# A change to a kernel

A Trainium2 kernel in Tile. Each change is traced through the code before it is run; then its result is given, and at the end why.

## The inputs

The reference program's inputs, by name, type and shape:

~~~text
x: float32 [16, 192, 64, 64]
L0_conv_ln1_w: float32 [192]
L0_conv_ln1_b: float32 [192]
L0_conv_in_proj_w: float32 [384, 192]
L0_conv_in_proj_b: float32 [384]
L0_conv_dw_k: float32 [192, 1, 3, 3]
L0_conv_le_k: float32 [192, 1, 3, 3]
L0_conv_decay_logits: float32 [4, 192]
L0_conv_mix_logits: float32 [4, 192]
L0_conv_input_scale: float32 [4, 192]
L0_conv_bn_w: float32 [192]
L0_conv_bn_b: float32 [192]
L0_conv_out_proj_w: float32 [192, 192]
L0_conv_out_proj_b: float32 [192]
L0_conv_ln2_w: float32 [192]
L0_conv_ln2_b: float32 [192]
L0_conv_fc1_w: float32 [768, 192]
L0_conv_fc1_b: float32 [768]
L0_conv_fc2_w: float32 [192, 768]
L0_conv_fc2_b: float32 [192]
L1_conv_w1: float32 [48, 192]
L1_conv_gamma: float32 [48]
L1_conv_beta: float32 [48]
L1_conv_running_mean: float32 [48]
L1_conv_running_var: float32 [48]
L1_conv_w2: float32 [1728, 48]
L1_conv_b2: float32 [1728]
L1_conv_bias: float32 [192]
~~~

## The kernel

This version passes the check below.

~~~python
from contextlib import ExitStack
import concourse.bass as bass
import concourse.tile as tile
from concourse import mybir
from concourse.masks import make_identity
from concourse._compat import with_exitstack
F32 = mybir.dt.float32
AF = mybir.ActivationFunctionType
ALU = mybir.AluOpType
AX = mybir.AxisListType
PSUM = bass.MemoryType.PSUM
C = 192
HW = 64
NPIX = HW * HW
RW = HW + 2
CH = 512
CR = CH // HW
NCH = NPIX // CH
GR = 2 * CR
NG = HW // GR
NFC = 6
RED = 48
NTAP = 4
GC = 8
NCG = C // GC
BR = 16
NB = HW // BR
AR = CR // 2
PARTS = ((1, 6), (6, 12), (12, 18), (18, NCG))
(LN1W, LN1B, INB, GTB, DW, LE, DEC, MIX, ISC, BNW, BNB, OUTB, LN2W, LN2B, FC2B, BIAS, B2) = (
    0, 1, 2, 3, 4, 13, 22, 26, 30, 34, 35, 36, 37, 38, 39, 40, 41)
NPRM = 50
@with_exitstack
def conv_block_kernel(ctx: ExitStack, tc: tile.TileContext, x, prm, w_in, w_out, w_fc1, b_fc1, w_fc2, w1, bn1, w2, out):
    nc = tc.nc
    n_img_all = x.shape[0]
    n_pairs = n_img_all // 2
    n_half = n_img_all // 2
    xv = x.rearrange("b c h w -> b c (h w)")
    ov = out.rearrange("b c h w -> b c (h w)")
    HALF = (slice(0, 64), slice(64, 128))
    ORDER = {mybir.EngineType.PE, mybir.EngineType.DVE, mybir.EngineType.Activation, mybir.EngineType.SP,
             mybir.EngineType.Pool}
    def stt(o, in0, scalar, in1, **kw):
        nc.vector.scalar_tensor_tensor(o, in0, scalar, in1, ALU.mult, ALU.add, **kw)
    def load_cls3(dst, src):
        v = src.rearrange("(t p) n -> p t n", p=64)
        nc.sync.dma_start(dst[0:64], v)
        nc.sync.dma_start(dst[64:128], v)
    cp = ctx.enter_context(tc.tile_pool(name="const", bufs=1))
    dram = ctx.enter_context(tc.tile_pool(name="dram", bufs=1, space=bass.MemoryType.DRAM))
    GE = 2 * GC * BR
    pg_d = [dram.tile([n_half, NB, 2 * HW, (hi - lo) * GE], F32, tag=f"pg_d{i}", name=f"pg_d{i}")
            for i, (lo, hi) in enumerate(PARTS)]
    mixed_d = dram.tile([n_half, NB, 2 * HW, NCG, GC * BR], F32, tag="mixed_d", name="mixed_d")
    dv_d = dram.tile([NCG, 3, 128, GC], F32, tag="dv_d", name="dv_d")
    lv_d = dram.tile([NCG, 2, 5, 128, GC // 2], F32, tag="lv_d", name="lv_d")
    pt3 = cp.tile([128, 3, NPRM], F32, tag="pt3", name="pt3")
    eps5 = cp.tile([128, 1], F32, tag="eps5", name="eps5")
    eps6 = cp.tile([128, 1], F32, tag="eps6", name="eps6")
    k2 = ctx.enter_context(tc.tile_pool(name="k2", bufs=1))
    wo = k2.tile([128, C], F32, tag="wo", name="wo")
    wo2 = k2.tile([128, 3, 128], F32, tag="wo2", name="wo2")
    wf1 = k2.tile([128, 3, NFC * 128], F32, tag="wf1", name="wf1")
    wf2 = k2.tile([128, NFC, C], F32, tag="wf2", name="wf2")
    bf1 = k2.tile([128, NFC], F32, tag="bf1", name="bf1")
    w1t = k2.tile([128, 3, RED], F32, tag="w1t", name="w1t")
    w2t = k2.tile([RED, NTAP, C], F32, tag="w2t", name="w2t")
    b1 = k2.tile([RED, 4], F32, tag="b1", name="b1")
    s1 = k2.tile([RED, 1], F32, tag="s1", name="s1")
    pv = k2.tile([128, 2, NPRM], F32, tag="pv", name="pv")
    mean_bd = k2.tile([128, 128], F32, tag="mean_bd", name="mean_bd")
    def load_weights(k):
        if k == 0:
            for q in HALF:
                nc.gpsimd.memset(mean_bd[q, q], 1.0 / C)
            nc.sync.dma_start(wo, w_out[0:128])
            for q in HALF:
                nc.sync.dma_start(wo2[q, :, q], w_out[128:C].rearrange("k (t m) -> k t m", m=64))
        elif k == 1:
            load_cls3(wf1, w_fc1)
        elif k == 2:
            nc.sync.dma_start(wf2, w_fc2.rearrange("(m p) c -> p m c", p=128))
        elif k == 3:
            nc.sync.dma_start(bf1, b_fc1)
            load_cls3(w1t, w1)
            nc.sync.dma_start(w2t, w2[:, 0:NTAP, :])
        else:
            nc.sync.dma_start(b1, bn1)
            nc.sync.dma_start(pv[:, 0], prm[0:128])
            for q in HALF:
                nc.sync.dma_start(pv[q, 1], prm[128:C])
    def finish_weights(k, pb):
        if k == 0:
            nc.scalar.activation(s1, b1[:, 3:4], AF.Sqrt, bias=eps5[0:RED])
            nc.vector.reciprocal(s1, s1)
            nc.vector.tensor_mul(s1, s1, b1[:, 0:1])
            for m in range(NFC):
                for t in range(3):
                    nc.tensor.matmul(pb[:, m:m + 1], wf1[0:64, t, 128 * m:128 * m + 128],
                                     pt3[0:64, t, LN2B:LN2B + 1], start=(t == 0), stop=(t == 2))
            nc.vector.tensor_add(bf1, bf1, pb[:, 0:NFC])
        else:
            nc.vector.tensor_scalar_mul(wf1[:, k - 1], wf1[:, k - 1], pt3[:, k - 1, LN2W:LN2W + 1])
    n_blk = n_half * NB
    NPG = n_blk * GE
    lowp = ctx.enter_context(tc.tile_pool(name="low", bufs=1))
    low = lowp.tile([128, NPG + 5 * HW * (GC // 2)], F32, tag="low", name="low")
    pg_even = low[:, 0:NPG].rearrange("p (n k c j) -> p n k c j", k=2, c=GC, j=BR)
    lm_even = low[:, NPG:].rearrange("p (k m c) -> p k m c", k=5, m=HW)
    tiles3 = lambda a: a.rearrange("p (t n) -> p t n", t=3)
    y_low = low[:, 0:6 * CH].rearrange("p (t w e) -> p t w e", t=3, w=2)
    x2s = [tiles3(low[:, (6 + 3 * i) * CH:(9 + 3 * i) * CH]) for i in range(2)]
    mxs = [tiles3(low[:, (12 + 3 * i) * CH:(15 + 3 * i) * CH]) for i in range(2)]
    early = ExitStack()
    ce = early.enter_context(tc.tile_pool(name="early", bufs=1))
    ident = ce.tile([128, 128], F32, tag="ident", name="ident")
    ones = ce.tile([128, 128], F32, tag="ones", name="ones")
    bias_g = ce.tile([128, C], F32, tag="bias_g", name="bias_g")
    dec_b = ce.tile([128, 2, C // 2], F32, tag="dec_b", name="dec_b")
    bias_q = ce.tile([128, 3, C // 2], F32, tag="bias_q", name="bias_q")
    stats = ce.tile([128, C, 6], F32, tag="stats", name="stats")
    mask = ce.tile([128, 2, 1, HW], F32, tag="mask", name="mask")
    dev = ce.tile([128, 2, C], F32, tag="dev", name="dev")
    mats = [{"dm": ce.tile([128, 3, HW, GC], F32, tag=f"dm{i}", name=f"dm{i}")} for i in range(2)]
    mats[0]["lm"] = lm_even
    bn_sc = cp.tile([128, 2], F32, tag="bn_sc", name="bn_sc")
    bn_bi = cp.tile([128, 2], F32, tag="bn_bi", name="bn_bi")
    mv = cp.tile([128, 2, 2], F32, tag="mv", name="mv")
    def load_dm(g):
        for i, q in enumerate(HALF):
            v = dv_d[g, :, 0:1, :]
            src = bass.AP(v.tensor, v.offset, [[GC, HW], [128 * GC, 3], [1, HW * GC]])
            (nc.sync, nc.gpsimd)[i].dma_start(mats[g % 2]["dm"][q].rearrange("p k m c -> p k (m c)"), src)
    def load_lm(g):
        n = GC // 2
        for i, q in enumerate(HALF):
            v = lv_d[g, i, :, 0:1, :]
            src = bass.AP(v.tensor, v.offset, [[n, HW], [128 * n, 5], [1, HW * n]])
            (nc.sync, nc.gpsimd)[i].dma_start(mats[g % 2]["lm"][q].rearrange("p k m c -> p k (m c)"), src)
    def load_x2(n):
        p, c = divmod(n, NCH)
        lo, hi = c * CH, (c + 1) * CH
        for i, q in enumerate(HALF):
            nc.sync.dma_start(x2s[n % 2][q], xv[2 * p + i, :, lo:hi].rearrange("(t p) n -> p t n", p=64))
    def load_y(n, y, queue, ts=(0, 1, 2)):
        p, c = divmod(n, NCH)
        for t, q, i, c0 in ((0, slice(0, 128), 0, 0), (1, slice(0, 128), 1, 0), (2, HALF[0], 0, 128), (2, HALF[1], 1, 128)):
            if t in ts:
                nq = (q.stop - q.start) // 32
                ih, i8 = divmod(2 * p + i, n_half)
                v = mixed_d[i8, c // 2, HALF[ih]].rearrange("w g e -> w (g e)")[:, c0 * BR:(c0 + 32 * nq) * BR]
                for wh in range(2):
                    queue.dma_start(y[q, t, wh], v[32 * wh:32 * wh + 32].rearrange("w (q e) -> q w e", q=nq))
    with ExitStack() as stage:
        ka = stage.enter_context(tc.tile_pool(name="ka", bufs=1))
        wi = ka.tile([128, 3, NCG, 2, GC], F32, tag="wi", name="wi")
        lo = slice(0, 64)
        w0 = wf2.rearrange("p m c -> p (m c)").rearrange("p (t n) -> p t n", t=3)
        room = wf1.rearrange("p t m -> p (t m)")
        cut = lambda p, at_, n: room[0:p, at_:at_ + n]
        dg = cut(64, 768, 576).rearrange("p (t k n) -> p t k n", t=3, k=3)
        lnb = cut(64, 1344, 384).rearrange("p (t n) -> p t n", t=3)
        mean_w = cut(64, 0, 128)
        dcol, imp = cut(64, 1728, 64), cut(64, 1792, 64)
        indt, svt = cut(3, 1984, 128), cut(3, 2112, C)
        dec = ka.tile([64, 3, 4], F32, tag="dec", name="dec")
        gain = ka.tile([64, 3, 4], F32, tag="gain", name="gain")
        tmp = ka.tile([64, 3, 4], F32, tag="tmp", name="tmp")
        red = ka.tile([64, 3], F32, tag="red", name="red")
        bp = ka.tile([64, 3], F32, tag="bp", name="bp")
        sv = ka.tile([64, 3, 3, 3], F32, tag="sv", name="sv")
        ind = ka.tile([128, 3], F32, tag="ind", name="ind")
        gts = {}
        def bank():
            return psa.tile([128, CH], F32, tag="pb", name="pb")
        def projection_weights():
            by_group = lambda v: v.rearrange("p (k g c) -> p g k c", k=2, c=GC)
            flat = lambda v: v.rearrange("p g k c -> p (g k c)")
            for t in range(3):
                nc.vector.tensor_scalar_mul(wi[:, t], by_group(w0[:, t]), pt3[:, t, LN1W:LN1W + 1])
            pc = bank()
            for t in range(3):
                nc.tensor.matmul(pc[:, 0:2 * C], mean_w, flat(wi[lo, t]), start=(t == 0), stop=(t == 2))
            return lambda: [nc.vector.tensor_sub(flat(wi[:, t]), flat(wi[:, t]), pc[:, 0:2 * C]) for t in range(3)]
        def decays():
            nc.scalar.activation(dec, pt3[lo, :, DEC:DEC + 4], AF.Sigmoid)
            nc.vector.tensor_scalar(dec, dec, 0.05, 0.995, ALU.max, ALU.min)
            nc.scalar.activation(tmp, pt3[lo, :, ISC:ISC + 4], AF.Tanh)
            nc.vector.tensor_scalar_add(tmp, tmp, 1.0)
            nc.vector.tensor_reduce(red, pt3[lo, :, MIX:MIX + 4], AX.X, ALU.max)
            for t in range(3):
                nc.vector.tensor_scalar(gain[:, t], pt3[lo, t, MIX:MIX + 4], red[:, t:t + 1], None, ALU.subtract)
            nc.scalar.activation(gain, gain, AF.Exp)
        def gains():
            nc.vector.tensor_reduce(red, gain, AX.X, ALU.add)
            nc.vector.reciprocal(red, red)
            nc.vector.tensor_mul(gain, gain, tmp)
            nc.vector.tensor_scalar(tmp, dec, -1.0, 1.0, ALU.mult, ALU.add)
            nc.vector.tensor_mul(gain, gain, tmp)
            for t in range(3):
                nc.vector.tensor_scalar_mul(gain[:, t], gain[:, t], red[:, t:t + 1])
        def diagonals(t):
            for k, v in enumerate((pt3[lo, t, GTB:GTB + 1], dec[:, t, 2:3], dec[:, t, 3:4])):
                nc.vector.tensor_scalar_mul(dg[:, t, k], ident[lo, lo], v)
            nc.vector.tensor_scalar_mul(lnb[:, t], ones[lo], pt3[lo, t, LN1B:LN1B + 1])
        def gate_bias():
            pb = bank()
            for t in range(3):
                nc.tensor.matmul(pb[:, 0:C], lnb[:, t], w0[lo, t, C:2 * C], start=(t == 0), stop=False)
            for t in range(3):
                nc.tensor.matmul(pb[:, 64 * t:64 * t + 64], ones[lo], dg[:, t, 0], start=False, stop=(t == 2))
            nc.vector.tensor_copy(bias_g, pb[:, 0:C])
        def by_half(dst, src):
            for i, q in enumerate(HALF):
                nc.vector.tensor_copy(dst[q].rearrange("p (g c) -> p g c", c=GC // 2),
                                      src[q].rearrange("p (g i c) -> p g i c", i=2, c=GC // 2)[:, :, i])
        def decay_rows():
            pd = bank()[:, 0:2 * C].rearrange("p (k c) -> p k c", k=2)
            for t in range(3):
                for k in range(2):
                    nc.tensor.matmul(pd[:, k, 64 * t:64 * t + 64], ones[lo], dg[:, t, 1 + k],
                                     start=(t == 0 and k == 0), stop=(t == 2 and k == 1))
            for k in range(2):
                by_half(dec_b[:, k], pd[:, k])
        def projection_bias():
            pbp = bank()
            for t in range(3):
                for u in range(3):
                    nc.tensor.matmul(pbp[lo, t:t + 1], w0[lo, u, 64 * t:64 * t + 64], pt3[lo, u, LN1B:LN1B + 1],
                                     start=(u == 0), stop=(u == 2))
            nc.vector.tensor_add(bp, pbp[lo, 0:3], pt3[lo, :, INB])
            nc.vector.memset(ind, 1.0)
            nc.vector.tensor_add(ind[:, 1:2], ident[:, 63:64], ident[:, 127:128])
            nc.vector.tensor_add(ind[:, 2:3], ident[:, 0:1], ident[:, 64:65])
        def tap_sums(t):
            taps9 = pt3[lo, t, DW:DW + 9].rearrange("p (i j) -> p j i", j=3)
            for k, rr in enumerate((slice(0, 3), slice(1, 3), slice(0, 2))):
                nc.vector.tensor_reduce(sv[:, t, k, 1:3], taps9[:, 0::2, rr], AX.X, ALU.add)
                nc.vector.tensor_reduce(sv[:, t, k, 0:1], taps9[:, 1:2, rr], AX.X, ALU.add)
                nc.vector.tensor_add(sv[:, t, k, 0:1], sv[:, t, k, 0:1], sv[:, t, k, 1:2])
                nc.vector.tensor_add(sv[:, t, k, 0:1], sv[:, t, k, 0:1], sv[:, t, k, 2:3])
            nc.vector.tensor_scalar_mul(sv[:, t], sv[:, t], bp[:, t:t + 1])
            nc.vector.tensor_scalar_mul(sv[:, t, :, 1:3], sv[:, t, :, 1:3], -1.0)
        def columns():
            pi = bank()
            nc.tensor.transpose(pi[0:3, 0:128], ind, ident)
            nc.vector.tensor_copy(indt, pi[0:3, 0:128])
        def sums_across(k):
            pr = bank()
            for t in range(3):
                nc.tensor.transpose(pr[0:3, 64 * t:64 * t + 64], sv[:, t, k], ident[lo, lo])
            nc.vector.tensor_copy(svt, pr[0:3, 0:C])
        def conv_bias(k):
            pq = bank()
            nc.tensor.matmul(pq[:, 0:C], indt, svt, start=True, stop=True)
            by_half(bias_q[:, k], pq[:, 0:C])
        slot = lambda k: cut(64, 384 * (k % 2), 384).rearrange("p (t n) -> p t n", t=3)
        def vector(k):
            gv = slot(k)
            nc.vector.memset(gv, 0.0)
            if k < 3:
                nc.vector.tensor_copy(gv[:, :, 62:65], pt3[lo, :, DW + 3 * k:DW + 3 * k + 3])
            elif k < 6:
                le = pt3[lo, :, LE + 3 * (k - 3):LE + 3 * (k - 3) + 3]
                nc.vector.tensor_copy(gv[:, :, 62:65], le[:, :, ::-1])
            else:
                nc.vector.tensor_copy(gv[:, :, 63:64], gain[:, :, k - 4:k - 3])
        def runs(t):
            gv = slot(4)
            if t == 0:
                nc.vector.memset(imp, 0.0)
            for k, vec in ((0, gv[:, t, 63:127]), (1, gv[:, t, 63::-1])):
                run = cut(64, 1856 + 64 * k, 64)
                nc.vector.tensor_scalar_mul(dcol, ones[lo, 0:64], dec[:, t, k:k + 1])
                nc.vector.tensor_copy(imp[:, 0:1], gain[:, t, k:k + 1])
                nc.vector.tensor_tensor_scan(run, dcol, imp, 0.0, ALU.mult, ALU.add)
                nc.vector.tensor_add(vec, vec, run)
        def positions(k):
            pg = bank()
            for t in range(3):
                nc.tensor.transpose(pg[:, 64 * t:64 * t + 64], slot(k)[:, t], ident[lo, lo])
            gts[k] = ka.tile([128, C], F32, tag="gt", name="gt", bufs=2)
            nc.scalar.copy(gts[k], pg[:, 0:C])
        def store_vector(k, part):
            queue = (nc.sync, nc.gpsimd)[part % 2]
            if k < 3:
                n = NCG // 2
                queue.dma_start(dv_d[part * n:part * n + n, k].rearrange("g s c -> s g c"),
                                  gts[k].rearrange("s (g c) -> s g c", c=GC)[:, part * n:part * n + n])
            else:
                n = NCG // 4
                queue.dma_start(lv_d[part * n:part * n + n, :, k - 3].rearrange("g i s c -> s (g i) c"),
                                  gts[k].rearrange("s (g c) -> s g c", c=GC // 2)[:, 2 * part * n:2 * part * n + 2 * n])
        side = {}
        def beside(n, f, *args):
            side.setdefault(n, []).append((f, args))
        beside(0, decays)
        beside(1, gains)
        for t in range(3):
            beside(2 + t, diagonals, t)
        beside(5, gate_bias)
        beside(6, decay_rows)
        beside(7, projection_bias)
        for t in range(3):
            beside(8 + t, tap_sums, t)
        beside(8, columns)
        for k in range(3):
            beside(11 + 2 * k, sums_across, k)
            beside(12 + 2 * k, conv_bias, k)
        for k, n in enumerate((9, 11, 13, 15, 19, 24, 28, 32)):
            beside(n, vector, k)
            if k == 4:
                for t in range(3):
                    beside(n + 1 + t, runs, t)
            end = n + (5 if k == 4 else 2)
            beside(end, positions, k)
            for part in range(2 if k < 3 else 4):
                beside(end + 1 + part, store_vector, k, part)
        for k in range(5):
            beside(40 + k, load_weights, k)
        beside(46, load_dm, 0)
        beside(47, load_lm, 0)
        beside(48, load_dm, 1)
        beside(50, lambda: finish_weights(0, bank()))
        for k in range(3):
            beside(51 + k, finish_weights, k + 1, None)
        xp = stage.enter_context(tc.tile_pool(name="xa", bufs=4))
        sp = stage.enter_context(tc.tile_pool(name="sa", bufs=2))
        stg = stage.enter_context(tc.tile_pool(name="stg", bufs=2))
        psa = stage.enter_context(tc.tile_pool(name="psa", bufs=1, space=PSUM))
        n_ac = n_pairs * NCH
        per = BR // AR
        xr = x.rearrange("b (t p) (j u r) w -> b u p t j (r w)", p=64, u=2, r=2)
        ast = [dict() for _ in range(n_ac)]
        stag = {}
        def load_a(n):
            blk, part = divmod(n, per)
            p, u = divmod(blk, 2)
            xa = xp.tile([128, 3, CH], F32, tag="xa", name="xa")
            for i, q in enumerate(HALF):
                for t in range(3):
                    (nc.sync, nc.gpsimd)[i].dma_start(
                        xa[q, t].rearrange("p (g n) -> p g n", n=128), xr[2 * p + i, u, :, t, part * AR:(part + 1) * AR])
            ast[n]["xa"] = xa
        def pixels(n, t, g):
            return ast[n]["xa"][:, t, g * 128:(g + 1) * 128]
        def turn(n):
            xt = psa.tile([128, 3, AR, 128], F32, tag="xt", name="ps_xt")
            for t in range(3):
                for g in range(AR):
                    nc.tensor.transpose(xt[:, t, g], pixels(n, t, g), ident)
            ast[n].update(xt=xt, st6=sp.tile([128, AR, 2, 6], F32, tag="st6", name="st6"),
                          mv=sp.tile([128, AR, 2, 2], F32, tag="mva", name="mva"))
        def variance(n, g):
            s = ast[n]
            for i, q in enumerate(HALF):
                nc.vector.bn_stats(s["st6"][:, g, i], s["xt"][:, :, g, q])
                nc.vector.bn_aggr(s["mv"][:, g, i], s["st6"][:, g, i])
        def deviation(n):
            rs = sp.tile([128, AR, 2], F32, tag="rsa", name="rsa")
            nc.scalar.activation(rs, ast[n]["mv"][:, :, :, 1], AF.Sqrt, bias=eps6)
            nc.vector.reciprocal(rs, rs)
            ast[n]["rs"] = rs
        def project(n):
            blk, part = divmod(n, per)
            if part == 0:
                both_i = stg.tile([128, 2, 2 * C, BR], F32, tag="stg", name="stg")
                stag[blk] = [both_i[:, i] for i in range(2)]
            for g in range(AR):
                ps = [psa.tile([128, 2 * C], F32, tag=f"pj{i}", name=f"ps_pj{i}", bufs=2) for i in range(2)]
                for t in range(3):
                    for i, q in enumerate(HALF):
                        nc.tensor.matmul(ps[i], pixels(n, t, g)[q], wi[q, t].rearrange("p g k c -> p (g k c)"),
                                         start=(t == 0), stop=(t == 2))
                if n + 1 < n_ac:
                    variance(n + 1, g)
                j, rs = part * AR + g, ast[n]["rs"]
                nc.vector.tensor_scalar_mul(stag[blk][0][:, :, j], ps[0], rs[:, g, 0:1])
                nc.scalar.activation(stag[blk][1][:, :, j], ps[1], AF.Copy, scale=rs[:, g, 1:2])
        def each(blk):
            p, u = divmod(blk, 2)
            for i in range(2):
                ih, i8 = divmod(2 * p + i, n_half)
                for par, q in enumerate(HALF):
                    yield i, par, q, i8, 2 * u + par, HALF[ih]
        def store_first(blk):
            for i, par, q, i8, b, qh in each(blk):
                (nc.gpsimd, nc.sync)[par].dma_start(pg_even[qh, i8 * NB + b].rearrange("p k c j -> p (k c j)"),
                                                    stag[blk][i][q, 0:2 * GC].rearrange("p o j -> p (o j)"))
        def store(blk, d, queues):
            lo_, hi_ = PARTS[d]
            for i, par, q, i8, b, qh in each(blk):
                queues[par].dma_start(pg_d[d][i8, b, qh],
                                      stag[blk][i][q, lo_ * 2 * GC:hi_ * 2 * GC].rearrange("p o j -> p (o j)"))
        with tc.manual_schedule(engines=ORDER):
            for dst, src in ((pt3, prm), (w0, w_in)):
                v = src.rearrange("(t p) n -> p t n", p=64)
                nc.sync.dma_start(dst[HALF[0]], v)
                nc.scalar.dma_start(dst[HALF[1]], v)
            make_identity(nc, ident)
            nc.vector.memset(mean_w, 1.0 / C)
            nc.vector.memset(ones, 1.0)
            nc.vector.memset(eps6, 1e-6)
            nc.vector.memset(eps5, 1e-5)
            nc.vector.memset(mask, 1.0)
            for k, r in ((0, 0), (1, HW - 1)):
                nc.vector.memset(mask[:, k, :, r:r + 1], 0.0)
            nc.gpsimd.memset(mean_bd, 0.0)
            nc.gpsimd.memset(wo2, 0.0)
            for c in range(3):
                load_a(c)
            centre = projection_weights()
            turn(0)
            for g in range(AR):
                variance(0, g)
            centre()
            deviation(0)
            for n in range(n_ac):
                if n + 3 < n_ac:
                    load_a(n + 3)
                blk, part = divmod(n, per)
                if blk:
                    if part == 0:
                        store_first(blk - 1)
                    store(blk - 1, part, (nc.gpsimd, nc.sync))
                    if part == per - 1:
                        stag.pop(blk - 1)
                if n + 1 < n_ac:
                    turn(n + 1)
                project(n)
                if n + 1 < n_ac:
                    deviation(n + 1)
                for f, args in side.pop(n, ()):
                    f(*args)
            store_first(blk)
            store(blk, 0, (nc.gpsimd, nc.sync))
            for d in range(1, len(PARTS)):
                store(blk, d, (nc.gpsimd, nc.gpsimd))
    with ExitStack() as stage:
        pg_odd = []
        kb = stage.enter_context(tc.tile_pool(name="kb", bufs=1))
        pg_odd.append(kb.tile([128, n_blk, 2, GC, BR], F32, tag="pg_o0", name="pg_o0"))
        wb = stage.enter_context(tc.tile_pool(name="wb", bufs=2))
        kc = stage.enter_context(tc.tile_pool(name="kc", bufs=1))
        psb = stage.enter_context(tc.tile_pool(name="psb", bufs=2, space=PSUM))
        n_bp = C // 2
        hp_ = GC // 2
        grp = [dict() for _ in range(NCG)]
        bst = [dict() for _ in range(n_bp)]
        def load_pg(g):
            s = grp[g]
            if g == 2:
                pg_odd.append(kc.tile([128, n_blk, 2, GC, BR], F32, tag="pg_o1", name="pg_o1"))
            s["pg"] = pg_even if g % 3 == 0 else pg_odd[g % 3 - 1]
            if g:
                d = [lo_ <= g < hi_ for lo_, hi_ in PARTS].index(True)
                lo_ = (g - PARTS[d][0]) * GE
                nc.sync.dma_start(s["pg"].rearrange("p n k c j -> p n (k c j)"),
                                  pg_d[d][:, :, :, lo_:lo_ + GE].rearrange("i b p e -> p (i b) e"))
        def depthwise(k):
            g, c = divmod(k, hp_)
            s = grp[g]
            ps = psb.tile([128, 2, CH], F32, tag="d", name="ps_d", bufs=2)
            def part(di, src, dst, stop=False):
                for ih, q in enumerate(HALF):
                    for i, o in enumerate(HALF):
                        ch = c + hp_ * i
                        nc.tensor.matmul(dst(ps[o, ih]), mats[g % 2]["dm"][q, di + 1, :, ch], src(s["pg"][q, :, 0, ch]),
                                         start=(di == 0), stop=stop)
            blocks = lambda a: a.rearrange("p (i b) j -> p i b j", b=NB)
            rows4 = lambda a: a.rearrange("p (i j b) -> p i b j", b=NB, j=BR)
            part(0, blocks, rows4)
            part(-1, lambda a: blocks(a)[:, :, 0:NB - 1], lambda a: rows4(a)[:, :, 1:NB])
            part(-1, lambda a: blocks(a)[:, :, NB - 1, 0:BR - 1], lambda a: rows4(a)[:, :, 0, 1:BR])
            part(1, lambda a: blocks(a)[:, :, 1:NB], lambda a: rows4(a)[:, :, 0:NB - 1])
            part(1, lambda a: blocks(a)[:, :, 0, 1:BR], lambda a: rows4(a)[:, :, NB - 1, 0:BR - 1], True)
            q = wb.tile([128, 2, CH], F32, tag="q", name="q", bufs=3)
            edge = lambda a, r: a.rearrange("p k (i h) -> p k i h", h=HW)[:, :, :, r]
            nc.scalar.activation(q, ps, AF.Identity, bias=bias_q[:, 0, k:k + 1])
            for e, r in ((1, 0), (2, HW - 1)):
                nc.scalar.activation(edge(q, r), edge(ps, r), AF.Identity, bias=bias_q[:, e, k:k + 1])
            bst[k]["q"] = q
        def tables(k):
            bst[k]["tab"] = []
            for d in range(2):
                tab = wb.tile([128, 2 * CH], F32, tag=f"tab{d}", name=f"tab{d}")
                nc.scalar.activation(tab.rearrange("p (n h) -> p n h", h=HW), mask[:, d].broadcast_to([128, n_img_all, HW]),
                                     AF.Copy, scale=dec_b[:, d, k:k + 1])
                bst[k]["tab"].append(tab)
        def scans(k):
            q = bst[k]["q"].rearrange("p i n -> p (i n)")
            bst[k]["v"] = []
            for d in range(2):
                tab = bst[k]["tab"][d]
                v = wb.tile([128, 2, CH], F32, tag=f"v{d}", name=f"v{d}")
                vf = v.rearrange("p i n -> p (i n)")
                if d == 0:
                    nc.vector.tensor_tensor_scan(vf, tab, q, 0.0, ALU.mult, ALU.add)
                else:
                    nc.vector.tensor_tensor_scan(vf[:, ::-1], tab[:, ::-1], q[:, ::-1], 0.0, ALU.mult, ALU.add)
                bst[k]["v"].append(v)
        def lmul(k, m, src, dst, start, stop):
            g, c = divmod(k, hp_)
            for i, q in enumerate(HALF):
                for ih, o in enumerate(HALF):
                    nc.tensor.matmul(dst(bst[k]["ps"][i][o]), mats[g % 2]["lm"][q, m, :, c], src(q, ih), start=start, stop=stop)
        def local(k):
            bst[k]["ps"] = [psb.tile([128, CH], F32, tag="l", name="ps_l", bufs=4) for _ in range(2)]
            img = lambda a: a.rearrange("p (n h) -> p n h", h=HW)
            q = bst[k]["q"]
            lmul(k, 1, lambda h, ih: q[h, ih], lambda a: a, True, False)
            lmul(k, 0, lambda h, ih: img(q[h, ih])[:, :, 0:HW - 1], lambda a: img(a)[:, :, 1:HW], False, False)
            lmul(k, 2, lambda h, ih: img(q[h, ih])[:, :, 1:HW], lambda a: img(a)[:, :, 0:HW - 1], False, False)
        def vertical(k):
            for d in range(2):
                lmul(k, 3 + d, lambda h, ih: bst[k]["v"][d][h, ih], lambda a: a, False, d == 1)
        def sigmoid(k):
            g, c = divmod(k, hp_)
            bst[k]["sg"] = []
            for i in range(2):
                ch = c + hp_ * i
                n = g * GC + ch
                sg = wb.tile([128, CH], F32, tag="sg", name="sg", bufs=4)
                nc.scalar.activation(sg.rearrange("p (i j b) -> p i j b", b=NB, j=BR),
                                     grp[g]["pg"][:, :, 1, ch].rearrange("p (i b) j -> p i j b", b=NB),
                                     AF.Sigmoid, bias=bias_g[:, n:n + 1])
                bst[k]["sg"].append(sg)
        def gate(k):
            g, c = divmod(k, hp_)
            s = grp[g]
            blocks = lambda a: a.rearrange("p (n j) -> p n j", j=BR)
            for i in range(2):
                ch = c + hp_ * i
                o = s["pg"][:, :, 0, ch]
                nc.vector.tensor_mul(o, blocks(bst[k]["ps"][i]), blocks(bst[k]["sg"][i]))
                nc.vector.bn_stats(stats[:, g * GC + ch], o)
            bst[k].clear()
            if c == hp_ - 1:
                for i0, i1 in ((0, n_half),) if g < NCG - 1 else ((0, 2), (2, n_half)):
                    nc.gpsimd.dma_start(mixed_d[i0:i1, :, :, g].rearrange("i b p e -> p (i b) e"),
                                        s["pg"][:, i0 * NB:i1 * NB, 0].rearrange("p n c j -> p n (c j)"))
                s.clear()
        def batch_norm(cls):
            chs = (slice(0, 128), slice(128, C))[cls]
            n = chs.stop - chs.start
            means = stats.rearrange("p c (e k) -> p k e c", k=3)[:, 1, :, chs]
            sums2 = stats.rearrange("p c (e k) -> p k e c", k=3)[:, 2, :, chs]
            dv = dev[:, :, chs]
            pm = psb.tile([128, CH], F32, tag="l", name="pm", bufs=4)
            for e in range(2):
                nc.tensor.matmul(pm[:, 0:n], ones, means[:, e], start=(e == 0), stop=(e == 1))
            nc.vector.scalar_tensor_tensor(dv, pm[:, 0:n].unsqueeze(1).broadcast_to([128, 2, n]), -1.0 / 256.0, means,
                                           ALU.mult, ALU.add)
            nc.vector.tensor_mul(dv, dv, dv)
            nc.vector.scalar_tensor_tensor(dv, sums2, 2.0 / (n_half * HW), dv, ALU.mult, ALU.add)
            pq = psb.tile([128, CH], F32, tag="l", name="pq", bufs=4)
            for part in (slice(0, 128),) if cls == 0 else HALF:
                for j, src in enumerate((means, dv)):
                    for e in range(2):
                        nc.tensor.matmul(pq[part, j:j + 1], src[:, e], ones[:, 0:1], start=(e == 0), stop=(e == 1))
            nc.vector.tensor_scalar_mul(mv[:, cls], pq[:, 0:2], 1.0 / 256.0)
            sc, bi = bn_sc[:, cls:cls + 1], bn_bi[:, cls:cls + 1]
            nc.scalar.activation(sc, mv[:, cls, 1:2], AF.Sqrt, bias=eps5)
            nc.vector.reciprocal(sc, sc)
            nc.vector.tensor_mul(sc, sc, pv[:, cls, BNW:BNW + 1])
            nc.vector.tensor_mul(bi, sc, mv[:, cls, 0:1])
            nc.vector.tensor_sub(bi, pv[:, cls, BNB:BNB + 1], bi)
        with tc.manual_schedule(engines=ORDER):
            load_pg(0)
            load_pg(1)
            load_pg(2)
            mats[1]["lm"] = kc.tile([128, 5, HW, hp_], F32, tag="lm1", name="lm1")
            load_lm(1)
            for k in range(-2, n_bp + 1):
                if 0 <= k + 1 < n_bp:
                    tables(k + 1)
                if k >= 1:
                    vertical(k - 1)
                    gate(k - 1)
                    g, c = divmod(k, hp_)
                    if c == 0 and 0 < g < NCG - 1:
                        load_lm(g + 1)
                    if c == 0 and g + 2 < NCG:
                        load_pg(g + 2)
                    if c == hp_ - 2 and g + 2 < NCG:
                        load_dm(g + 2)
                if 0 <= k + 1 < n_bp:
                    scans(k + 1)
                if k + 2 < n_bp:
                    depthwise(k + 2)
                if 0 <= k < n_bp:
                    local(k)
                    sigmoid(k)
                if k == n_bp - 5 * hp_:
                    batch_norm(0)
                if k == n_bp - hp_:
                    load_y(0, y_low, nc.sync, (0, 1))
                    load_x2(0)
                    load_x2(1)
            load_y(0, y_low, nc.sync, (2,))
            batch_norm(1)
    early.close()
    k3 = ctx.enter_context(tc.tile_pool(name="k3", bufs=1))
    n_img = 2
    ximg = [k3.tile([128, 3, HW + 1, RW], F32, tag=f"ximg{i}", name=f"ximg{i}") for i in range(n_img)]
    def border(xi):
        nc.gpsimd.memset(xi[:, :, 0:1], 0.0)
        nc.gpsimd.memset(xi[:, :, :, 0:1], 0.0)
        nc.gpsimd.memset(xi[:, :, :, RW - 1:RW], 0.0)
    spare = ximg[1].rearrange("p t h w -> p (t h w)")
    ys = {n // 2: spare[:, (n - 2) * 3 * CH:n * 3 * CH].rearrange("p (t w e) -> p t w e", t=3, w=2) for n in range(2, NCH, 2)}
    ys[0] = y_low
    pool2 = k3.tile([128, 3, 2], F32, tag="pool2", name="pool2")
    hp2 = ctx.enter_context(tc.tile_pool(name="h2", bufs=2))
    wp = ctx.enter_context(tc.tile_pool(name="w2", bufs=1))
    op = ctx.enter_context(tc.tile_pool(name="o2", bufs=2))
    ps2 = ctx.enter_context(tc.tile_pool(name="ps2", bufs=1, space=PSUM))
    n_ch = n_pairs * NCH
    NPS = NFC // 2
    st = [dict() for _ in range(n_ch)]
    pst = [dict() for _ in range(n_pairs)]
    def both(ps, w, rhs, start, stop):
        for i, q in enumerate(HALF):
            nc.tensor.matmul(ps[q], w(i), rhs(i), start=start, stop=stop)
    def img_of(n):
        r = 1 + (n % NCH) * CR
        return ximg[(n // NCH) % n_img][:, :, r:r + CR, 1:1 + HW]
    def rows(a):
        return a.rearrange("p (h w) -> p h w", w=HW)
    def load(n):
        if n >= 2:
            load_x2(n)
        st[n].update(x2=x2s[n % 2])
    def load_mixed(n):
        if n % 2 == 0 and n >= NCH:
            ys[n // 2] = y_low
            load_y(n, y_low, nc.sync)
    def unmix(n):
        c, y = n % NCH, ys[n // 2]
        mx = mxs[n % 2]
        r0 = (c % 2) * CR
        for t in range(3):
            blocks = y[:, t].rearrange("p wh (c j) -> p j wh c", j=BR)[:, r0:r0 + CR]
            nc.vector.transpose(mx[:, t].rearrange("p (r wh w) -> p r wh w", wh=2, w=32), blocks)
        st[n].update(mx=mx)
    def bn_gelu(n):
        mx = st[n]["mx"]
        nc.scalar.activation(mx[:, 0:2], mx[:, 0:2], AF.Gelu, bias=bn_bi[:, 0:1], scale=bn_sc[:, 0:1])
        nc.scalar.activation(mx[:, 2], mx[:, 2], AF.Gelu, bias=bn_bi[:, 1:2], scale=bn_sc[:, 1:2])
    def out_proj(n, t):
        s, img = st[n], img_of(n)
        ps = ps2.tile([128, CH], F32, tag="a", name="ps_o")
        both(ps, lambda i: wo[:, 64 * t:64 * t + 64], lambda i: s["mx"][:, i], True, False)
        both(ps, lambda i: wo2[:, t, HALF[i]], lambda i: s["mx"][:, 2], False, True)
        nc.vector.scalar_tensor_tensor(img[:, t], rows(ps), pt3[:, t, OUTB:OUTB + 1], rows(s["x2"][:, t]),
                                       ALU.add, ALU.add)
        if t == 1:
            s["sm"] = hp2.tile([128, CH], F32, tag="sm", name="sm")
            nc.vector.tensor_add(rows(s["sm"]), img[:, 0], img[:, 1])
        if t == 2:
            nc.vector.tensor_add(rows(s["sm"]), rows(s["sm"]), img[:, 2])
    def center(n):
        s = st[n]
        pm = ps2.tile([128, CH], F32, tag="a", name="ps_m")
        both(pm, lambda i: mean_bd[:, HALF[i]], lambda i: s["sm"], True, True)
        h = hp2.tile([128, 3, CH], F32, tag="h2", name="h2")
        nc.vector.tensor_sub(h.rearrange("p t (h w) -> p t h w", w=HW), img_of(n),
                             rows(pm).unsqueeze(1).broadcast_to([128, 3, CR, HW]))
        sq = wp.tile([128, 3, CH], F32, tag="sq2", name="sq2")
        nc.scalar.activation(sq, h, AF.Square)
        sm = hp2.tile([128, CH], F32, tag="sm", name="sm_sq")
        nc.vector.tensor_add(sm, sq[:, 0], sq[:, 1])
        nc.vector.tensor_add(sm, sm, sq[:, 2])
        s.update(h=h, sm=sm)
    def normalize(n):
        s = st[n]
        pw = ps2.tile([128, CH], F32, tag="a", name="ps_v")
        both(pw, lambda i: mean_bd[:, HALF[i]], lambda i: s["sm"], True, True)
        rs = hp2.tile([128, CH], F32, tag="rs2", name="rs2", bufs=1)
        nc.scalar.activation(rs, pw, AF.Sqrt, bias=eps6)
        nc.vector.reciprocal(rs, rs)
        nc.vector.tensor_mul(s["h"], s["h"], rs.unsqueeze(1).broadcast_to([128, 3, CH]))
    def first(n, k):
        s = st[n]
        s["gl", k] = []
        for m in (2 * k, 2 * k + 1):
            pf = ps2.tile([128, 2, CH], F32, tag="f1", name="ps_f1", bufs=2)
            for t in range(3):
                for i, q in enumerate(HALF):
                    nc.tensor.matmul(pf[:, i], wf1[q, t, 128 * m:128 * m + 128], s["h"][q, t],
                                     start=(t == 0), stop=(t == 2))
            gl = wp.tile([128, 2, CH], F32, tag="gl", name="gl", bufs=4)
            nc.scalar.activation(gl, pf, AF.Gelu, bias=bf1[:, m:m + 1])
            s["gl", k].append(gl)
    def second(n, k):
        s = st[n]
        if k == 0:
            s["po"] = [ps2.tile([128, CH], F32, tag="f2", name="ps_f2", bufs=3) for _ in range(3)]
        for j, gl in enumerate(s.pop(("gl", k))):
            m = 2 * k + j
            for t in range(3):
                both(s["po"][t], lambda i: wf2[:, m, 64 * t:64 * t + 64], lambda i: gl[:, i], m == 0, m == NFC - 1)
    def final(n):
        p, c = divmod(n, NCH)
        if c == 0:
            pst[p]["sums"] = hp2.tile([128, 3, NCH], F32, tag="sums", name="sums")
        img = img_of(n)
        for t in range(3):
            nc.vector.scalar_tensor_tensor(img[:, t], rows(st[n]["po"][t]), pt3[:, t, FC2B:FC2B + 1], img[:, t],
                                           ALU.add, ALU.add, accum_out=pst[p]["sums"][:, t, c:c + 1])
        st[n].clear()
    def pooled(p):
        s = pst[p]
        pool = hp2.tile([128, 3], F32, tag="pool", name="pool")
        nc.vector.tensor_reduce(pool, s["sums"], AX.X, ALU.add)
        for i, q in enumerate(HALF):
            nc.vector.tensor_scalar_mul(pool2[q, :, i], pool[q], 1.0 / NPIX)
    def squeeze(p):
        s = pst[p]
        pt = ps2.tile([128, CH], F32, tag="a", name="ps_t")
        for t in range(3):
            nc.tensor.matmul(pt[0:RED, 0:2], w1t[:, t], pool2[:, t], start=(t == 0), stop=(t == 2))
        red = hp2.tile([RED, 2], F32, tag="red2", name="red2")
        nc.vector.tensor_scalar(red, pt[0:RED, 0:2], b1[:, 2:3], s1, ALU.subtract, ALU.mult)
        nc.vector.tensor_scalar(red, red, b1[:, 1:2], 0.0, ALU.add, ALU.max)
        s["red"] = red
    def excite(p):
        s = pst[p]
        pk = ps2.tile([128, 3, NTAP, 1], F32, tag="a", name="ps_k")
        for t in range(3):
            for k in range(NTAP):
                both(pk[:, t, k], lambda i: w2t[:, k, 64 * t:64 * t + 64], lambda i: s["red"][:, i:i + 1], True, True)
        taps = hp2.tile([128, 3, NTAP], F32, tag="taps", name="taps")
        nc.vector.tensor_add(taps, pk[:, :, :, 0], pt3[:, :, B2:B2 + NTAP])
        s["taps"] = taps
    def dynamic(p, g, t):
        xi, taps, r = ximg[p % n_img], pst[p]["taps"], g * GR
        o = op.tile([128, GR, HW], F32, tag="o", name="o")
        for k in range(NTAP):
            src = xi[:, t, r + k // 3:r + k // 3 + GR, k % 3:k % 3 + HW]
            w = taps[:, t, k:k + 1]
            if k == 0:
                nc.scalar.activation(o, src, AF.Identity, bias=pt3[:, t, BIAS:BIAS + 1], scale=w)
            else:
                stt(o, src, w, o)
        for i, q in enumerate(HALF):
            nc.gpsimd.dma_start(ov[2 * p + i, 64 * t:64 * t + 64, r * HW:(r + GR) * HW], o[q].rearrange("p h w -> p (h w)"))
    def at(f, n, *a):
        if 0 <= n < n_ch:
            f(n, *a)
    pieces = []
    def piece():
        if pieces:
            dynamic(*pieces.pop(0))
    with tc.manual_schedule(engines=ORDER):
        for n in range(-3, n_ch + 2):
            ended = (n - 1) // NCH if n >= NCH and (n - 1) % NCH == NCH - 1 else None
            if n == -3:
                for c in range(2, NCH, 2):
                    load_y(c, ys[c // 2], nc.gpsimd)
                border(ximg[0])
                nc.vector.memset(pool2, 0.0)
            if n == NCH - 3:
                border(ximg[1])
            at(load, n + 3)
            at(unmix, n + 3)
            at(load_mixed, n + 4)
            at(first, n, 0)
            at(bn_gelu, n + 3)
            at(out_proj, n + 2, 0)
            piece()
            at(second, n - 1, NPS - 1)
            at(final, n - 1)
            if ended is not None:
                pooled(ended)
            at(center, n + 1)
            at(first, n, 1)
            if ended is not None:
                squeeze(ended)
            at(out_proj, n + 2, 1)
            at(second, n, 0)
            piece()
            at(normalize, n + 1)
            at(first, n, 2)
            if ended is not None:
                excite(ended)
                pieces += [(ended, g, t) for g in range(NG) for t in range(3)]
            at(out_proj, n + 2, 2)
            at(second, n, 1)
        while pieces:
            piece()
def _layout(i):
    import numpy as np
    f = {k: np.asarray(v) for k, v in i.items()}
    p0, p1 = "L0_conv_", "L1_conv_"
    col = lambda v: v.reshape(C, -1)
    prm = [f[p0 + "ln1_w"], f[p0 + "ln1_b"], f[p0 + "in_proj_b"][:C], f[p0 + "in_proj_b"][C:], f[p0 + "dw_k"],
           f[p0 + "le_k"], f[p0 + "decay_logits"].T, f[p0 + "mix_logits"].T, f[p0 + "input_scale"].T, f[p0 + "bn_w"],
           f[p0 + "bn_b"], f[p0 + "out_proj_b"], f[p0 + "ln2_w"], f[p0 + "ln2_b"], f[p0 + "fc2_b"], f[p1 + "bias"],
           f[p1 + "b2"]]
    laid = {
        "x": f["x"],
        "prm": np.concatenate([col(v) for v in prm], axis=1),
        "w_in": f[p0 + "in_proj_w"].T,
        "w_out": f[p0 + "out_proj_w"].T,
        "w_fc1": f[p0 + "fc1_w"].T,
        "b_fc1": f[p0 + "fc1_b"].reshape(NFC, 128).T,
        "w_fc2": f[p0 + "fc2_w"].T,
        "w1": f[p1 + "w1"].T,
        "bn1": np.stack([f[p1 + n] for n in ("gamma", "beta", "running_mean", "running_var")], axis=1),
        "w2": f[p1 + "w2"].reshape(C, 9, RED).transpose(2, 1, 0),
    }
    return {k: np.ascontiguousarray(v) for k, v in laid.items()}
def kernel(**inputs):
    import concourse.bacc as _bacc
    from concourse.bass_utils import run_bass_kernel_spmd as _run
    nc = _bacc.Bacc("TRN2", target_bir_lowering=False, num_devices=1)
    arrays, args = {}, []
    for name, a in _layout(inputs).items():
        arrays[f"in_{name}_dram"] = a
        args.append(nc.dram_tensor(f"in_{name}_dram", a.shape, mybir.dt.from_np(a.dtype), kind="ExternalInput").ap())
    args.append(nc.dram_tensor("out_0_dram", inputs["x"].shape, F32, kind="ExternalOutput").ap())
    with tile.TileContext(nc) as tc:
        conv_block_kernel(tc, *args)
    r = _run(nc, [arrays], core_ids=[0])
    return r.results[0]["out_0_dram"]
~~~

## The check

Each version is built for the chip and then run in the instruction-level simulator with its race detector on. The run must end, and the outputs must be finite and agree with the reference within bounds. A version can fail by a data race, a semaphore race, a deadlock, NaN or inf, wrong values, a read of memory that it has not written, or a refusal by the build. The simulator fills memory that was never written with NaN and refuses most reads of bytes that still belong to an earlier tile. Tile gives a tile its slot at its first write; tiles of one tag take their slots in the order in which the code first writes them, while other ready work may be reordered; a deadlock over slots is found when the kernel is built. The race detector takes semaphore waits and drains, with what follows from them, as order. Queue order serves between TensorE's matmuls and transposes, except in the row-tile case below; on another engine it does not order a compute instruction's write after an earlier compute instruction's read, whatever the distance. It also counts as data races, when nothing orders them, two engines on one PSUM bank and 32-partition quadrant, reads included; two matmuls from different row tiles of one tiling mode into one bank and quadrant; and two Pool instructions in which different Q7 cores both read or both write the same 16 partitions, the cores being counted from each operand's start partition. A wait on an engine's compute instruction covers its earlier compute instructions. Most reads of SBUF or PSUM bytes last written under another tensor's name are refused, padding included.

## Change 1, to the kernel above

~~~diff
--- before.py
+++ after.py
@@ -60,7 +60,7 @@
     eps6 = cp.tile([128, 1], F32, tag="eps6", name="eps6")
     k2 = ctx.enter_context(tc.tile_pool(name="k2", bufs=1))
     wo = k2.tile([128, C], F32, tag="wo", name="wo")
-    wo2 = k2.tile([128, 3, 128], F32, tag="wo2", name="wo2")
+    wo2 = k2.tile([128, C], F32, tag="wo2", name="wo2")
     wf1 = k2.tile([128, 3, NFC * 128], F32, tag="wf1", name="wf1")
     wf2 = k2.tile([128, NFC, C], F32, tag="wf2", name="wf2")
     bf1 = k2.tile([128, NFC], F32, tag="bf1", name="bf1")
@@ -76,7 +76,7 @@
                 nc.gpsimd.memset(mean_bd[q, q], 1.0 / C)
             nc.sync.dma_start(wo, w_out[0:128])
             for q in HALF:
-                nc.sync.dma_start(wo2[q, :, q], w_out[128:C].rearrange("k (t m) -> k t m", m=64))
+                nc.sync.dma_start(wo2[q], w_out[128:C])
         elif k == 1:
             load_cls3(wf1, w_fc1)
         elif k == 2:
@@ -151,7 +151,8 @@
                 ih, i8 = divmod(2 * p + i, n_half)
                 v = mixed_d[i8, c // 2, HALF[ih]].rearrange("w g e -> w (g e)")[:, c0 * BR:(c0 + 32 * nq) * BR]
                 for wh in range(2):
-                    queue.dma_start(y[q, t, wh], v[32 * wh:32 * wh + 32].rearrange("w (q e) -> q w e", q=nq))
+                    qd, k = (q, wh) if t < 2 else (HALF[wh], i)
+                    queue.dma_start(y[qd, t, k], v[32 * wh:32 * wh + 32].rearrange("w (q e) -> q w e", q=nq))
     with ExitStack() as stage:
         ka = stage.enter_context(tc.tile_pool(name="ka", bufs=1))
         wi = ka.tile([128, 3, NCG, 2, GC], F32, tag="wi", name="wi")
@@ -407,7 +408,6 @@
             for k, r in ((0, 0), (1, HW - 1)):
                 nc.vector.memset(mask[:, k, :, r:r + 1], 0.0)
             nc.gpsimd.memset(mean_bd, 0.0)
-            nc.gpsimd.memset(wo2, 0.0)
             for c in range(3):
                 load_a(c)
             centre = projection_weights()
@@ -641,8 +641,10 @@
         mx = mxs[n % 2]
         r0 = (c % 2) * CR
         for t in range(3):
-            blocks = y[:, t].rearrange("p wh (c j) -> p j wh c", j=BR)[:, r0:r0 + CR]
-            nc.vector.transpose(mx[:, t].rearrange("p (r wh w) -> p r wh w", wh=2, w=32), blocks)
+            kinds = ("p k (c j) -> p j k c", "p (r k w) -> p r k w") if t < 2 else ("p k (c j) -> p k j c", "p (k r w) -> p k r w")
+            blocks = y[:, t].rearrange(kinds[0], j=BR)
+            blocks = blocks[:, r0:r0 + CR] if t < 2 else blocks[:, :, r0:r0 + CR]
+            nc.vector.transpose(mx[:, t].rearrange(kinds[1], k=2, w=32), blocks)
         st[n].update(mx=mx)
     def bn_gelu(n):
         mx = st[n]["mx"]
@@ -651,8 +653,12 @@
     def out_proj(n, t):
         s, img = st[n], img_of(n)
         ps = ps2.tile([128, CH], F32, tag="a", name="ps_o")
-        both(ps, lambda i: wo[:, 64 * t:64 * t + 64], lambda i: s["mx"][:, i], True, False)
-        both(ps, lambda i: wo2[:, t, HALF[i]], lambda i: s["mx"][:, 2], False, True)
+        for wh, qr in enumerate(HALF):
+            for i, q in enumerate(HALF):
+                nc.tensor.matmul(ps[q].rearrange("p (r k w) -> p r k w", k=2, w=32)[:, :, wh], wo2[qr, 64 * t:64 * t + 64],
+                                 s["mx"][qr, 2, 256 * i:256 * i + 256].rearrange("p (r w) -> p r w", w=32),
+                                 start=True, stop=False)
+        both(ps, lambda i: wo[:, 64 * t:64 * t + 64], lambda i: s["mx"][:, i], False, True)
         nc.vector.scalar_tensor_tensor(img[:, t], rows(ps), pt3[:, t, OUTB:OUTB + 1], rows(s["x2"][:, t]),
                                        ALU.add, ALU.add)
         if t == 1:
~~~

### Trace

1. Hunks in diff order.
   - `wo2` changes from `[128, 3, 128]` to `[128, C]`, same tag, in pool `k2`.
   - `load_weights(0)` fills `wo2[q]` from `w_out[128:C]` for both halves.
   - `load_y`: for t = 2 the destination becomes `y[HALF[wh], 2, i]` instead of `y[HALF[i], 2, wh]`.
   - The Pool memset of `wo2` is removed.
   - `unmix`: for t = 2 the views become `p k j c` in and `p (k r w)` out, with k now the image.
   - `out_proj`: four K=64 matmuls with `start=True` come first, on the PSUM tile of tag "a", then the `wo` pair with `start=False, stop=True`.

2. `wo2` writers. Does anything read bytes of it that nobody wrote? The two DMAs write partitions 0-63 and 64-127, each `[64, 192]` from `w_out[128:192]`, which is `[64, 192]`. That covers the whole tile. The old memset served the off-diagonal zeros of the block-diagonal layout, and the new readers take only `wo2[qr, 64 * t:64 * t + 64]`, columns 0..191. All bytes are written under that name, so the removed memset leaves no gap. The tile shrinks from 1536 to 768 bytes per partition, so space is no concern.

3. `load_y` at t = 2. The entry (2, HALF[0], 0, 128) gives nq = 2, and `v` is 64 w-rows by 64·16 = 1024 elements. For wh = 0 the source is `[2, 32, 512]` and the destination `y[0:64, 2, 0]` is 64×512. For wh = 1 it is `y[64:128, 2, 0]`. The entry with i = 1 fills k = 1 in both halves. All four quarters are covered once. Partition 32·q' + w of half wh holds pixel column 32·wh + w of channels 128 + 32·q' + 0..31, with free order (c, j).

4. `unmix` at t = 2. `y[:, 2]` viewed `p k (c j) -> p k j c` is `[128, 2, 16, 32]`, sliced on j to `[128, 2, 8, 32]`. The output `p (k r w)` with k = 2 and w = 32 gives r = 8, total 512. Each 32-by-32 block turns (w, c) into (c, w) within its quadrant. Partition 64·wh + ch then holds channel 128 + ch, columns image·256 + r·32 + w. For an odd chunk r0 = 8 and the slice is 8..16, in range. The layout is consistent.

5. `bn_gelu` uses `bn_sc[:, 1:2]` over all partitions. `pv[q, 1]` holds channels 128..191 in both halves and `batch_norm(1)` computes both halves over `HALF`. Partition p still means channel 128 + p % 64, so this stands.

6. Operand shapes in `out_proj`. `ps[q]` viewed as `p r k w`, sliced at k = wh, is `[64, 8, 32]`, at columns 64r + 32wh + w. The moving operand `s["mx"][qr, 2, 256i:256i+256]` is `[64, 8, 32]`. The stationary operand is `[64, 64]` on the same partitions `qr`. The output fits one 2 KiB bank. Both SBUF operands start at 0 or 64. Legal, and algebraically image i, width half wh goes to the right pixels.

7. Written bits. Is it sound to use `start=True` twice on one bank and partition half? Order for q = 0:64:
   - wh = 0, i = 0: clears the bits of the bank in quadrants 0 and 1, writes columns with column % 64 < 32, sets their bits.
   - wh = 1, i = 0: `start=True` again, same bank, same quadrants. The PSUM page of the Trainium skill says such a matmul clears bits over the whole 2 KiB bank across the quadrants written. The wh = 0 columns keep data but lose their bits. Only columns with column % 64 ≥ 32 end up set.
   - `wo` matmul, `start=False`, all 512 columns: it adds at the wh = 1 columns and overwrites at the wh = 0 columns.

   So the left 32 pixels of each row lose the contribution of channels 128..191. Partitions 64:128 follow the same course with i = 1. This repeats for every t and n. On a chip the result would be finite and wrong.

8. Row tiles. Which array rows do the four matmuls use, and where do they write? With K = 64 and M = 64:
   - wh0,i0: rows 0-63, output partitions 0-63.
   - wh0,i1: rows 0-63, output partitions 64-127.
   - wh1,i0: rows 64-127, output partitions 0-63.
   - wh1,i1: rows 64-127, output partitions 64-127.

   The first and third come from different row tiles of one 64-row tiling mode and target one bank ("a" is one `[128, 512]` F32 tile, 2048 bytes) and quadrants 0 and 1. The second and fourth do the same in quadrants 2 and 3. Disjoint columns do not separate them, since the conflict is per bank and quadrant.

9. Is there order between them? Nothing in the lines puts a wait on the first matmul's completion before the third. All are PE instructions in `manual_schedule` order. Any wait the third needs is on the transpose, the gelu or the `wo2` DMA, none of which follows from the first matmul. By the check, queue order between TensorE instructions does not serve across row tiles. The PSUM page says software must synchronise different row tiles on one bank, and that such pairs collide.

10. Comparison with the other K = 64 users. `depthwise` writes `ps[o, ih]`, row half ih to bank ih. `lmul` writes `bst[k]["ps"][i]`, one bank per row half. `first` writes `pf[:, i]`, and `project` uses `ps[i]`. Each gives a row half its own bank. The old `out_proj` was K = 128 throughout, with no row tiles. The new code is the only place where both row halves meet in one bank.

11. The later `wo` pair is K = 128, full rows, a different tiling mode, so the pairs named in step 8 are the ones that count.

12. Weighing. Two faults stand: the unordered pair of row tiles in the PSUM bank (steps 8 and 9), present at the first `out_proj(0, 0)` on every schedule, and the lost partial sums (step 7). The race is met first, while the simulation runs. The forecast is a data race on PSUM, with wrong values as the next candidate.

Verdict before the run: it fails with a data race (chance of passing: 3 in 100).

### Result

The version failed with a data race.

~~~text
PsumBankConflict: PSUM bank conflict (core 0): PE WRITE(ps_o_12295) and the earlier PE WRITE(ps_o_12295) both use PSUM bank 0, partitions 0-31, and nothing orders them: the earlier instruction is PE instruction #6240 and engine PE is only synchronized with PE instructions through #6239. PSUM collision: two Tensor Engine matmuls from different row tiles (stationary operands at SBUF partitions 0 and 64, tiling mode 64x64) write the same PSUM bank quadrant (partitions 0-63 and 0-63) without ordering. The PE array runs different row tiles of one tiling mode concurrently; on trn2 this is NRT error 1004 (PSUM_COLLISION) at 4 or more fp32 columns per matmul and silently wrong sums at 1-2 columns.
Prior Instruction I-12296 :  PE Matmult wait:S[Activation_49]>=1008 out=[dt.float32@ps_o_12295_set:[[512, 64], [64, 8], [1, 32]]] in=[dt.float32@low_87_set+7168:[[9472, 64], [1, 256]], dt.float32@wo2_74_set:[[192, 64], [1, 64]]] start_tensor_calc=True stop_tensor_calc=False tile_size=(64, 64) tile_position=(0, 0) 
Current Instruction I-12298 :  PE Matmult out=[dt.float32@ps_o_12295_set+32:[[512, 64], [64, 8], [1, 32]]] in=[dt.float32@low_87_set+613376:[[9472, 64], [1, 256]], dt.float32@wo2_74_set+12288:[[192, 64], [1, 64]]] start_tensor_calc=True stop_tensor_calc=False tile_size=(64, 64) tile_position=(64, 0) 
~~~

## Trying a fix

Steps 8 and 9 found this: #6240 (`wo2` partition 0) and I-12298 (partition 64) share bank 0. Row halves need disjoint quadrants or banks; `ps2` fills all eight banks. Images instead of width halves on partition halves supply quadrants, and cure step 7's second `start=True` too.

~~~diff
--- before.py
+++ after.py
@@ -152,6 +152,5 @@
                 v = mixed_d[i8, c // 2, HALF[ih]].rearrange("w g e -> w (g e)")[:, c0 * BR:(c0 + 32 * nq) * BR]
                 for wh in range(2):
-                    qd, k = (q, wh) if t < 2 else (HALF[wh], i)
-                    queue.dma_start(y[qd, t, k], v[32 * wh:32 * wh + 32].rearrange("w (q e) -> q w e", q=nq))
+                    queue.dma_start(y[q, t, wh], v[32 * wh:32 * wh + 32].rearrange("w (q e) -> q w e", q=nq))
     with ExitStack() as stage:
         ka = stage.enter_context(tc.tile_pool(name="ka", bufs=1))
@@ -642,8 +641,6 @@
         r0 = (c % 2) * CR
         for t in range(3):
-            kinds = ("p k (c j) -> p j k c", "p (r k w) -> p r k w") if t < 2 else ("p k (c j) -> p k j c", "p (k r w) -> p k r w")
-            blocks = y[:, t].rearrange(kinds[0], j=BR)
-            blocks = blocks[:, r0:r0 + CR] if t < 2 else blocks[:, :, r0:r0 + CR]
-            nc.vector.transpose(mx[:, t].rearrange(kinds[1], k=2, w=32), blocks)
+            blocks = y[:, t].rearrange("p wh (c j) -> p j wh c", j=BR)[:, r0:r0 + CR]
+            nc.vector.transpose(mx[:, t].rearrange("p (r wh w) -> p r wh w", wh=2, w=32), blocks)
         st[n].update(mx=mx)
     def bn_gelu(n):
@@ -654,10 +651,6 @@
         s, img = st[n], img_of(n)
         ps = ps2.tile([128, CH], F32, tag="a", name="ps_o")
-        for wh, qr in enumerate(HALF):
-            for i, q in enumerate(HALF):
-                nc.tensor.matmul(ps[q].rearrange("p (r k w) -> p r k w", k=2, w=32)[:, :, wh], wo2[qr, 64 * t:64 * t + 64],
-                                 s["mx"][qr, 2, 256 * i:256 * i + 256].rearrange("p (r w) -> p r w", w=32),
-                                 start=True, stop=False)
-        both(ps, lambda i: wo[:, 64 * t:64 * t + 64], lambda i: s["mx"][:, i], False, True)
+        both(ps, lambda i: wo[:, 64 * t:64 * t + 64], lambda i: s["mx"][:, i], True, False)
+        both(ps, lambda i: wo2[HALF[i], 64 * t:64 * t + 64], lambda i: s["mx"][HALF[i], 2], False, True)
         nc.vector.scalar_tensor_tensor(img[:, t], rows(ps), pt3[:, t, OUTB:OUTB + 1], rows(s["x2"][:, t]),
                                        ALU.add, ALU.add)
~~~

Row tile 0 now writes only partitions 0-63 and row tile 64 only 64-127, so the two K = 64 matmuls share no quadrant. The `wo` matmuls start each half over all 512 columns, and `wo2` adds to every one. The compact, unpadded `wo2` stays. The remaining risk is the order between the K = 128 writes and the K = 64 additions behind them, which is queue order across tiling modes; the check should accept it, so a pass is likely. Chance of passing: 88 in 100.

The patched version passed the check.

The pass confirms that the unpadded `wo2`, without its memset, serves K = 64 matmuls whose row tiles keep to their own partition halves; the patched version was not run on a chip. The patch cures the fault with no added wait. It gives up the `load_y` and `unmix` hunks and the split by width. "Row halves need disjoint quadrants or banks" is too strict: a wait between the two matmuls would order them as well.

## Why change 1 failed

The rule goes by bank and quadrant, so disjoint columns do not help; the check and the Trainium skill's PSUM page both state it. Before the change every matmul of `out_proj` was K=128, so there were no row tiles to keep apart.

A chip would be harmed: the PSUM page reports error 1004 from 4 fp32 columns per matmul, and these write 256 each. The cleared bits would also lose the `wo2` part of the left 32 pixels of each row; not run.

The trace in hindsight. The forecast was right, and for the right cause. Steps 8 and 9 decided it, and the printed instruction without a wait bears out step 9.

Step 7's second fault, the `wh` = 0 columns losing their bits to the second `start=True`, follows from the PSUM page, but the run stopped before it could show. The patched version does not have it: in each partition half only the `wo` matmul starts, over all 512 columns. Of what the trace closed, the compact `wo2` of step 2 and the `bn_gelu` reading of step 5 stand in the patched version; the layouts of steps 3 and 4 were taken back.

To carry over. When a K=128 matmul is split into K=64 matmuls from SBUF partitions 0 and 64, check that the two row halves write different PSUM banks or different quadrants, or are ordered by a wait or an explicit drain, and that no second `start=True` falls in a bank and quadrant whose first group is still to be added to.
